# A change to a kernel

A Trainium2 kernel in raw Bass. Each change is traced through the code before it is run; then its result is given, and at the end why.

## The inputs

From the reference program:

~~~python
kernel_name = 'mk_gps_d1_gnn_r32_2ffeb4'
~~~

The reference program's inputs, by name, type and shape:

~~~text
x: float32 [512, 1024]
src: int32 [8192]
dst: int32 [8192]
L0_gnn_W_hh: float32 [2048, 1024]
L0_gnn_b_hh: float32 [1024]
L0_gnn_W_oo: float32 [2048, 1024]
L0_gnn_b_oo: float32 [1024]
L0_gnn_W_ho: float32 [2048, 1024]
L0_gnn_b_ho: float32 [1024]
L0_gnn_W_a: float32 [1024, 1]
L0_gnn_b_a: float32 [1]
L0_gnn_W_hn: float32 [2048, 1024]
L0_gnn_b_hn: float32 [1024]
L0_gnn_W_on: float32 [2048, 1024]
L0_gnn_b_on: float32 [1024]
L0_mix_w_qkv: float32 [1024, 3072]
L0_mix_b_qkv: float32 [3072]
L0_mix_w_proj: float32 [1024, 1024]
L0_mix_b_proj: float32 [1024]
L0_ffn_ln1_g: float32 [1024]
L0_ffn_ln1_b: float32 [1024]
L0_ffn_w1: float32 [128, 1024]
L0_ffn_b1: float32 [128]
L0_ffn_ln2_g: float32 [128]
L0_ffn_ln2_b: float32 [128]
L0_ffn_w2: float32 [1024, 128]
L0_ffn_b2: float32 [1024]
~~~

## The kernel

This version passes the check below. Parts that the changes do not touch are left out, as marked.

~~~python
import numpy as np
import concourse.bass as bass
from concourse import mybir
F32 = mybir.dt.float32
F32R = mybir.dt.float32r
BF16 = mybir.dt.bfloat16
FP16 = mybir.dt.float16
I32 = mybir.dt.int32
U32 = mybir.dt.uint32
ALU = mybir.AluOpType
ACT = mybir.ActivationFunctionType
AX = mybir.AxisListType
RMAX = bass.bass_isa.ReduceOp.max
RADD = bass.bass_isa.ReduceOp.add
P = 128
N = 512
# ... lines 17 to 22 left out
CW = 512
HALF = KT * CW // 2
# ... lines 25 to 27 left out
T_HO = (E - E_HH - E_OO) // P
T_OO = E_OO // P
T_RAW = T_HO + T_OO
NB = N // P
S_HO = T_HO + NB - 1
S_OO = T_OO + NB - 1
T_GATHERED = S_HO + S_OO
UT = T_GATHERED + E_HH // P
PLACE = 13
LN_EPS = 1e-5
# ... lines 38 to 50 stand in the diff
ROWS.update({c: [1, 2, 3] for c in (ON0, ON1, BON0, BON1)})
ROWS.update({c: [0, 1] for c in HH})
FIRST = {}
_n = 0
for _c in range(CHUNKS):
# ... lines 56 to 80 stand in the diff
    table_d = nc.dram_tensor("edge_tables", (2 * 2 * N, D), F32, kind="Internal").ap()
    table_tiles = table_d.rearrange("(b m p) d -> b m p d", m=MT, p=P)
    top_d = nc.dram_tensor("node_top", (MT, P, D), F32, kind="Internal").ap()
    mix_d = nc.dram_tensor("mix_out", (MT, P, D), F32, kind="Internal").ap()
# ... lines 85 to 90 left out
    def sb(name, shape, dt, at=None):
        size = int(np.prod(shape[1:])) * mybir.dt.size(dt)
        return nc.alloc_sbuf_tensor_at(name, shape, dt, offset=region(size) if at is None else at)
# ... lines 94 to 96 left out
    A_raw = sb("A_raw", [P, NB, N], F32, at_xT_lo)
# ... lines 98 to 140 left out
    at_q = region(8192)
    feat_src_hi = sb("feat_src_hi", [P, KT, E_HH], F32R, at_q)
    qT0 = sb("qT0", [P, 4, N], F32, at_q)
    above = sb("above", [P, 3, ET], F32, at_q)
    in_block = sb("in_block", [P, NB, T_RAW], F32, at_q + 768)
    counted = sb("counted", [P, NB, T_RAW], F32, at_q + 1760)
    placed = sb("placed", [P, NB, T_RAW], F32, at_q + 2752)
    position = sb("position", [P, T_RAW], F32, at_q + 3744)
    tile_no = sb("tile_no", [P, T_RAW], F32, at_q + 4000)
    place_no = sb("place_no", [P, T_RAW], F32, at_q + 4256)
    dst_1 = sb("dst_1", [P, T_RAW], F32, at_q + 4512)
    seg_ends = sb("seg_ends", [P, 2 * NB + 1], F32, at_q + 4768)
    seg_offset = sb("seg_offset", [P, 2 * NB], F32, at_q + 4832)
    seg_tiles = sb("seg_tiles", [P, 2 * NB], F32, at_q + 4864)
    first_tile = sb("first_tile", [P, NB, 2], F32, at_q + 4896)
# ... lines 156 to 162 stand in the diff
    g1_bc = sb("g1_bc", [P, D], F32, at_q)
    bb1_bc = sb("bb1_bc", [P, D], F32, at_q + 4096)
    oT_hi = [sb(f"oT_hi{k}", [P, N], F32R, (at_b + 8192, at_big + 40960)[k // 4] + 2048 * (k % 4))
             for k in range(KT)]
    oT_lo = [sb(f"oT_lo{k}", [P, N], F32R, (at_q, at_b)[k // 4] + 2048 * (k % 4)) for k in range(KT)]
# ... lines 168 to 184 left out
    bias_bc = sb("bias_bc", [P, CW], F32, at_bhl)
    at_run = region(4096)
    run = sb("running_max", [P, N], F32, at_run)
    m_bc = sb("max_bc", [P, N], F32, at_run + 2048)
# ... lines 189 to 199 left out
    src_i = sb("src_i", [P, ET], I32)
    dst_i = sb("dst_i", [P, ET], I32)
    src_f = sb("src_f", [P, UT], F32)
# ... lines 203 to 209 stand in the diff
    logit = sb("logit", [P, UT], F32)
    mx_e = sb("max_of_edge", [P, UT], F32)
    ex = sb("ex", [P, UT], F32)
# ... lines 213 to 228 left out
    bank_low = nc.alloc_psum_tensor("bank_low", [P, NB, CW], F32)
    bank_high = nc.alloc_psum_tensor("bank_high", [P, NB, CW], F32)
    bank = [t[:, i, :] for t in (bank_low, bank_high) for i in range(NB)]
# ... lines 232 to 237 left out
    bias_loaded = sem("bias_loaded")
    consts_ready = sem("consts_ready")
    dve_consts = sem("dve_consts")
    idx_ready = sem("idx_ready")
# ... lines 242 to 250 left out
    seeded = sem("seeded")
# ... lines 252 to 346 left out
    def use_of(kind, a, j):
        return USES.index((kind, a, j))
    def evac_no(c, i):
        return FIRST[c] + i + 1 - sum(len(ROWS[b]) for b in HH + (PR0, PR1) if b < c)
    bank_of, bank_free, owner = {}, {}, {}
    turn = 0
    for c in range(BON0):
        for i in range(len(ROWS[c])):
            if c in (HHB0, HHB1):
# ... lines 356 to 361 left out
    def was_read(c, i):
        if c in HH:
            return hh_read, 2 * (c == HHB1) + i + 1
        if c in (PR0, PR1):
            return x_added, MT * (c == PR1) + i + 1
        return evac_done, evac_no(c, i) + HEAD
    seeds = {}
    for c in BIASED:
        for i in range(len(ROWS[c])):
            pc, pi = bank_free[c, i]
            key = (c - 1, -1) if pc < c - 1 else (c - 1, len(ROWS[pc]) if pc in HH + (PR0, PR1) else pi)
            seeds.setdefault(key, []).append((c, i))
    seed_order = [row for key in sorted(seeds) for row in seeds[key]]
    def seed_no(c, i):
        return seed_order.index((c, i)) + 1
    def seeds_to(c):
        return sum(len(ROWS[b]) for b in BIASED if b < c)
    def stored_no(c):
        return sum(len(ROWS[b]) for b in STORED if b < c)
    block_cm = nc.Block()
    block = block_cm.__enter__()
    @block.sync
    def _(sp):
        def load_x(m):
# ... lines 386 to 395 stand in the diff
        def load_x_part(c):
            col = 0 if c == PR0 else CW
            if c == PR0:
                sp.wait_ge(oT_lo_done, KT)
            else:
                sp.wait_ge(x_added, MT)
            for m in range(MT):
                sp.dma_start(x_part[:, m, :], x[m, :, col:col + CW]).then_inc(x_part_loaded, 16)
# ... lines 404 to 409 left out
        sp.dma_start(w1_raw[:, :], w1).then_inc(w12_loaded, 16)
        sp.dma_start(w2_raw[:, :, :], w2).then_inc(w12_loaded, 16)
        for h in range(2):
            sp.wait_ge(w_lo_done, h + 1)
            load_half(1, h)
        for m in range(MT):
            sp.wait_ge(xn_ready, m + 1)
            sp.dma_start(xn_d[m], xn[:, m, :]).then_inc(xn_stored, 16)
        def load_next(c, h):
            sp.wait_ge(w_lo_done, 2 * (c - 1) + h + 1)
# ... lines 420 to 433 stand in the diff
                sp.wait_ge(prod_ready, FIRST[HN1] + HEAD)
                for m in range(MT):
                    sp.dma_start(xn_raw[:, m, :], xn_d[m]).then_inc(xnr_loaded, 16)
            if c in STORED:
                dram = mix_d if c in (PR0, PR1) else top_d
                col = 0 if c in (HN0, ON0, PR0) else CW
                for i, m in enumerate(ROWS[c]):
                    store((stored_no(c) + i) % 2, dram[m, :, col:col + CW], was_read(c, i))
            if c < ON1:
# ... lines 443 to 446 left out
        for s in range(2):
            sp.wait_ge(stage_stored[s], 16 * (stored_no(ON1 + 1) // 2))
        sp.wait_ge(xn_lo_done, KT)
        for m in range(MT):
            sp.dma_start(top[:, m, :], top_d[m]).then_inc(top_loaded, 16)
        for m in range(MT):
            sp.wait_ge(z_psum, m + 1)
            sp.dma_start(x2[:, m, :], mix_d[m]).then_inc(mix_loaded[m], 16)
        sp.wait_ge(z_psum, KT)
        sp.dma_start(g1_bc[:, :], ln1_g.partition_broadcast(P)).then_inc(bc_loaded, 16)
        sp.dma_start(bb1_bc[:, :], ln1_b.partition_broadcast(P)).then_inc(bc_loaded, 16)
        sp.dma_start(b2_bc[:, :], b2.partition_broadcast(P)).then_inc(bc_loaded, 16)
        sp.dma_start(b1_bc[:, :], b1.partition_broadcast(P)).then_inc(bc_loaded, 16)
        sp.dma_start(g2_bc[:, :], ln2_g.partition_broadcast(P)).then_inc(bc_loaded, 16)
        sp.dma_start(bb2_bc[:, :], ln2_b.partition_broadcast(P)).then_inc(bc_loaded, 16)
        for h in range(2):
            sp.wait_ge(prod_ready, FIRST[BON0] + 5 + HEAD)
            sp.dma_start(bhn1[:, h, :], wt[BHN1, :, h * HALF:(h + 1) * HALF]).then_inc(bhn1_loaded, 16)
        for j, m in enumerate(ORDER):
            sp.wait_ge(o_done, 2 * (j + 1))
            sp.dma_start(out[m], hbuf[:, m, :]).then_inc(out_stored, 16)
        sp.wait_ge(out_stored, 16 * MT)
    @block.gpsimd
    def _(pool):
# ... lines 471 to 500 left out
        for side, index in enumerate((src_i, dst_i)):
            for u in range(2):
                pool.indirect_dma_start(
                    feat_raw[:, side, u, :], None, xn_d.rearrange("m p d -> (m p) d"),
                    bass.IndirectOffsetOnAxis(ap=index[:, T_RAW + u:T_RAW + u + 1].bitcast(U32), axis=0),
# ... lines 506 to 508 left out
        def gather(t, dest, index, landed, op=ALU.bypass):
            nodes = 2 * N if t < S_HO else 4 * N
            pool.indirect_dma_start(
                dest, None, table_d[0:nodes, :],
                bass.IndirectOffsetOnAxis(ap=index[:, t:t + 1].bitcast(U32), axis=0), compute_op=op,
            ).then_inc(landed, 16)
        pool.wait_ge(idx_ready, 5)
        for t in range(T_GATHERED + LAG):
            if t == S_HO:
                for s in range(2):
                    pool.wait_ge(stage_stored[s], 16 * (TABLES * MT // 2))
            if t < T_GATHERED:
# ... lines 521 to 524 left out
                if t in ADDED_HERE:
                    n = ADDED_HERE.index(t)
# ... lines 527 to 530 left out
            if u >= 0 and u not in ADDED_HERE:
# ... lines 532 to 536 left out
        pool.partition_all_reduce(m_bc[:, :], run[:, :], P, RMAX).then_inc(max_done, 1)
# ... lines 538 to 542 left out
        for n, (m, which) in enumerate(POWERS):
            power(n)
            if which == "r2":
                pool.wait_ge(bc_loaded, 16 * 6)
                pool.wait_ge(x2_done, ORDER.index(m) + 1)
                pool.tensor_tensor(x2[:, m, :], x2[:, m, :], b2_bc[:, :], ALU.add).then_inc(xb_done, 1)
    @block.scalar
    def _(act):
        act.sem_inc(evac_done, HEAD)
        act.dma_start(src_i[:, :], src).then_inc(small_loaded, 16)
        act.dma_start(dst_i[:, :], dst).then_inc(small_loaded, 16)
# ... lines 554 to 559 stand in the diff
            ins.then_inc(act_step, 1)
            act.wait_ge(act_step, steps[0])
        def hi_half(c, h):
# ... lines 563 to 584 left out
                act.wait_ge(stage_stored[slot], free)
            act.activation(stage[:, slot, :], bank[b][:, :], ACT.Copy).then_inc(evac_done, 1)
        def seed(c, i):
            for nc_, ni in seeds.get((c, i), ()):
# ... lines 589 to 594 stand in the diff
                if c == 0:
                    transposed_hi(3)
                hi_half(c + 1, 1)
                seed(c, -1)
# ... lines 599 to 630 left out
        def attend(a, j):
            u = use_of("z", a, j)
            act.wait_ge(att_psum, 4 * a + j + 1)
            act.wait_ge(tmp_used, u - 1)
            act.activation(tmp[:, u % 2, :], bank[6 + j % 2][:, :], ACT.Copy).then_inc(zb_copied, 1)
            act.wait_ge(tmp_used, u + 1)
            act.activation(oT_hi[4 * a + j][:, :], qT[a][:, j, :], ACT.Copy).then_inc(oT_hi_done, 1)
        act.wait_ge(dve_consts, 2)
# ... lines 639 to 644 stand in the diff
            if c == K1:
# ... lines 646 to 659 stand in the diff
                if c in (K0, K1):
                    positive_part(c, i, use_of("k", int(c == K1), m), kbuf[:, m, :])
                elif c in (V0, V1):
                    act.wait_ge(prod_ready, n + 1 + HEAD)
                    act.activation(vbuf[:, m, :, 0:P], bank[bank_of[c, i]][:, :].rearrange("p (j e) -> p j e", j=4), ACT.Copy).then_inc(evac_done, 1)
                elif c in (Q0, Q1):
                    a = int(c == Q1)
                    pair = 4 * a + i
                    positive_part(c, i, use_of("q", a, i), qT[a][:, i, :], neg=nbq[:, pair:pair + 1], pos=bq_sb[:, pair:pair + 1])
                elif c in STORED and c not in (PR0, PR1):
# ... lines 670 to 678 stand in the diff
                    act.activation(xn_hi[k][:, :, :], xn_raw[:, :, k * P:(k + 1) * P], ACT.Copy).then_inc(xn_hi_done, 1)
        def exponents(n, a, b):
            act.wait_ge(ex_asked, n)
            act.activation(ex[:, a:b], ex[:, a:b], ACT.Exp).then_inc(ex_done, 1)
        hi_half(BON0, 1)
        exponents(1, 0, T_EARLY)
        exponents(2, T_EARLY, UT)
# ... lines 686 to 688 left out
        for b in range(NB):
# ... lines 690 to 719 left out
    @block.vector
    def _(dve):
        steps = [0]
        asked = [0]
        def step(ins):
            steps[0] += 1
            ins.then_inc(dve_step, 1)
            dve.wait_ge(dve_step, steps[0])
# ... lines 728 to 730 left out
            return asked[0]
        dve.memset(f32(sel8[64:128, :, :]), 0.0)
        dve.memset(ones16[:, :], 1.0)
# ... lines 734 to 739 stand in the diff
        dve.memset(f32(rz_hl[64:128, :]), 0.0)
        steps[0] += 1
        def normalise(m):
            dve.wait_ge(rstd_done, m + 1)
            v, y, a, r = (sm[:, i, m:m + 1] for i in range(4))
            step(dve.tensor_tensor(a, y, y, ALU.mult))
            step(dve.tensor_tensor(a, a, v, ALU.mult))
            step(dve.tensor_scalar(a, a, -0.5, 1.5, ALU.mult, ALU.add))
            step(dve.tensor_tensor(r, y, a, ALU.mult))
            dve.tensor_scalar(xn[:, m, :], x_in[:, m, :], mv[:, m, 0:1], r, ALU.subtract, ALU.mult).then_inc(xn_ready, 1)
# ... lines 750 to 755 left out
        def lo_half(c, h):
            hi, lo = w_half(c, h)
            dve.wait_ge(w_hi_done, 2 * c + h + 1)
            dve.tensor_tensor(lo, raw[:, h, :], f32(hi), ALU.subtract).then_inc(w_lo_done, 1)
# ... lines 760 to 766 left out
        def count_segments():
            dve.tensor_copy(src_f[:, T_GATHERED:UT], src_raw[:, T_RAW:ET])
            dve.tensor_copy(dst_f[:, T_GATHERED:UT], dst_raw[:, T_RAW:ET])
            dve.tensor_scalar(dst_1[:, :], dst_raw[:, 0:T_RAW], 1.0, None, ALU.add)
            for b in range(1, NB):
                last = dve.tensor_scalar(above[:, b - 1, :], dst_raw[:, :], float(b * P), None, ALU.is_ge)
            step(last)
            dve.tensor_scalar(in_block[:, 0, :], above[:, 0, 0:T_RAW], -1.0, 1.0, ALU.mult, ALU.add)
            for b in range(1, NB - 1):
                dve.tensor_tensor(in_block[:, b, :], above[:, b - 1, 0:T_RAW], above[:, b, 0:T_RAW], ALU.subtract)
            step(dve.tensor_copy(in_block[:, NB - 1, :], above[:, NB - 2, 0:T_RAW]))
            flat = in_block[:, :, :].rearrange("p b t -> p (b t)")
            step(dve.tensor_tensor_scan(counted[:, :, :].rearrange("p b t -> p (b t)"), flat, flat, 0.0, ALU.add, ALU.max))
            ends = seg_ends[:, 1:2 * NB + 1].rearrange("p (b k) -> p b k", k=2)
# ... lines 781 to 783 left out
            dve.tensor_tensor(seg_rows[:, :], seg_ends[:, 1:2 * NB + 1], seg_ends[:, 0:2 * NB], ALU.subtract).then_inc(seg_ready, 1)
        def place_edges():
            dve.wait_ge(seg_psum, 1)
            step(dve.tensor_scalar(seg_tiles[:, :], bank[7][:, 2 * NB:4 * NB], 1.0 / P, 63.5 / P, ALU.mult, ALU.add))
            step(dve.tensor_scalar(seg_tiles[:, :], seg_tiles[:, :], ROUND, None, ALU.add))
            step(dve.tensor_scalar(seg_tiles[:, :], seg_tiles[:, :], ROUND, None, ALU.subtract))
            for b in range(1, NB):
                step(dve.tensor_tensor(first_tile[:, b, :], first_tile[:, b - 1, :], seg_tiles[:, 2 * b - 2:2 * b], ALU.add))
            firsts = first_tile[:, :, :].rearrange("p b k -> p (b k)")
            step(dve.scalar_tensor_tensor(out=seg_offset[:, :], in0=firsts, scalar=float(P), in1=bank[7][:, 0:2 * NB], op0=ALU.mult, op1=ALU.add))
            step(dve.tensor_tensor(seg_offset[:, :], seg_offset[:, :], seg_ends[:, 0:2 * NB], ALU.subtract))
            for b in range(NB):
                for k, cols in enumerate((slice(0, T_HO), slice(T_HO, T_RAW))):
                    last = dve.scalar_tensor_tensor(out=placed[:, b, cols], in0=counted[:, b, cols], scalar=seg_offset[:, 2 * b + k:2 * b + k + 1],
                                                    in1=in_block[:, b, cols], op0=ALU.add, op1=ALU.mult)
# ... lines 799 to 802 left out
            step(dve.tensor_scalar(tile_no[:, :], position[:, :], 1.0 / P, -64.5 / P, ALU.mult, ALU.add))
            step(dve.tensor_scalar(tile_no[:, :], tile_no[:, :], ROUND, None, ALU.add))
            step(dve.tensor_scalar(tile_no[:, :], tile_no[:, :], ROUND, None, ALU.subtract))
            step(dve.scalar_tensor_tensor(out=place_no[:, :], in0=tile_no[:, :], scalar=-float(P), in1=position[:, :], op0=ALU.mult, op1=ALU.add))
        def spread(ap, n, w):
            return ap.unsqueeze(2).broadcast_to([P, n, w])
        def along(ap, n, w):
            return ap.unsqueeze(1).broadcast_to([P, n, w])
        def place_rows(t, n):
            cols = slice(t, t + n)
            first, w, values = (0, S_HO, ho_values[:, cols]) if t < T_HO else (S_HO, S_OO, oo_values[:, t - T_HO:t - T_HO + n])
            same = same_tile[:, 0:n, 0:w]
            dve.tensor_tensor(hot_place[:, cols, :], along(one_up, n, P), spread(place_no[:, cols], n, P), ALU.is_equal).then_inc(place_ready, 1)
            step(dve.tensor_tensor(same, along(iota[:, first:first + w], n, w), spread(tile_no[:, cols], n, w), ALU.is_equal))
            dve.tensor_tensor(values[:, :, 0, :], same, spread(src_raw[:, cols], n, w), ALU.mult).then_inc(place_ready, 1)
# ... lines 818 to 823 stand in the diff
                    if b == 1:
                        ins = dve.tensor_scalar(block_f[:, first:first + w], iota[:, first:first + w], edge, None, ALU.is_ge)
                    else:
# ... lines 827 to 833 stand in the diff
                dve.tensor_copy(src_f[:, cols], bank[6][:, at:at + w])
# ... lines 835 to 842 stand in the diff
        statistics(1)
        lo_first(0)
        transposed_lo(0)
# ... lines 846 to 853 left out
        lo_half(1, 0)
        transposed_lo(3)
        dve.wait_ge(small_loaded, 16 * 5)
        dve.tensor_scalar(nbq[:, :], bq_sb[:, :], -1.0, None, ALU.mult).then_inc(dve_consts, 1)
# ... lines 858 to 862 left out
        for n, w in enumerate((w1_raw[:, :], w2_flat)):
            dve.tensor_reduce(wsum[:, n:n + 1], w, AX.X, ALU.add, apply_absolute_value=True).then_inc(wsum_done, 1)
        lo_half(1, 1)
        lo_half(2, 0)
# ... lines 867 to 869 left out
        step(dve.tensor_scalar(wmean[:, :], wtot[:, :], 1.0 / (H * D), 1e-5, ALU.mult, ALU.max))
        step(dve.reciprocal(wscale[:, :], wmean[:, :]))
        step(dve.tensor_scalar(wback[:, :], wmean[:, :], 1.0 / 127.0, None, ALU.mult))
        for t in range(0, 2 * PLACE, PLACE):
            place_rows(t, PLACE)
        lo_half(2, 1)
        lo_half(3, 0)
# ... lines 877 to 879 left out
        for n, (w, dest) in enumerate(((w1_raw[:, :], w1T[:, :, :].rearrange("p k h -> p (k h)")), (w2_flat, w2T[:, :]))):
            step(dve.tensor_scalar(wq_tmp[:, :], w, wscale[:, n:n + 1], ROUND, ALU.mult, ALU.add))
            step(dve.tensor_scalar(wq_tmp[:, :], wq_tmp[:, :], ROUND + 1.0, ROUND - 1.0, ALU.min, ALU.max))
            ins = dve.tensor_scalar(dest, wq_tmp[:, :], ROUND, None, ALU.subtract)
            ins.then_inc(wq_done, 1)
            dve.wait_ge(wq_done, n + 1)
# ... lines 886 to 900 stand in the diff
            if t in ADDED_HERE:
                n = ADDED_HERE.index(t)
                dve.wait_ge(src_landed[s], landed)
                dve.wait_ge(dst_landed[s], landed)
                dve.tensor_tensor(row, row, dst_rows[:, n % SECOND, :], ALU.add).then_inc(row_added_here, 1)
                catch_up()
                dve.wait_ge(row_added_here, n + 1)
            else:
                catch_up()
                dve.wait_ge(dst_landed[s], landed)
            dve.scalar_tensor_tensor(out=row, in0=row, scalar=0.0, in1=wa_bc[:, :], op0=ALU.max, op1=ALU.mult,
# ... lines 912 to 914 left out
        def catch_up():
            if behind:
                take_max(behind.pop())
        def mask_others(t):
            w, nodes = (P, one_up) if t < T_GATHERED else (N, iota[:, :])
            dve.tensor_scalar(other[:, t % 2, 0:w], nodes, dst_f[:, t:t + 1], NEG, ALU.not_equal, ALU.mult).then_inc(edge_mask, 1)
        def take_max(t):
            k = order_of_max[0] = order_of_max[0] + 1
            dve.wait_ge(edge_mask, k)
            if t < T_GATHERED:
                dve.wait_ge(edge_dot, t + 1)
# ... lines 926 to 932 stand in the diff
        order_of_max = [0]
        next_tile = [0]
        def edge_work(c, h):
            for _ in range(TILES.get(c, (0, 0))[h]):
                edge_tile(next_tile[0])
                next_tile[0] += 1
# ... lines 939 to 945 left out
        def hh_logits(half, i):
            c = (HHB0, HHB1)[half]
            catch_up()
            dve.wait_ge(prod_ready, FIRST[c] + i + 1 + HEAD)
            dve.scalar_tensor_tensor(out=other[:, i, :], in0=bank[bank_of[c, i]][:, :], scalar=0.0,
                                     in1=wa_bc[:, half * CW:(half + 1) * CW], op0=ALU.max, op1=ALU.mult,
                                     accum_out=logit_hh[:, half, i:i + 1]).then_inc(hh_read, 1)
            dve.wait_ge(hh_read, 2 * half + i + 1)
        def finish_hh():
            dve.wait_ge(hh_read, 4)
            catch_up()
            step(dve.tensor_tensor(logit[:, T_GATHERED:UT], logit_hh[:, 0, :], logit_hh[:, 1, :], ALU.add))
            for t in (T_GATHERED, T_GATHERED + 1):
# ... lines 959 to 964 stand in the diff
            lo_half(c, 1)
            edge_work(c, 0)
            lo_half(c + 1, 0)
            edge_work(c, 1)
        def add_kq(kind, a, j):
            u = use_of(kind, a, j)
            n_exp = {("k", 0): 0, ("k", 1): 4, ("q", 0): 8, ("q", 1): 12}[kind, a] + j
            dest = kbuf[:, j, :] if kind == "k" else qT[a][:, j, :]
            dve.wait_ge(kq_exp_done, n_exp + 1)
            dve.tensor_tensor(dest, dest, tmp[:, u % 2, :], ALU.add).then_inc(tmp_used, 1)
# ... lines 975 to 981 left out
        def attend(a, j):
            u = use_of("z", a, j)
            dve.wait_ge(zb_copied, 4 * a + j + 1)
            dve.tensor_tensor(qT[a][:, j, :], bank[4 + j % 2][:, :], tmp[:, u % 2, :], ALU.mult).then_inc(tmp_used, 1)
            dve.wait_ge(oT_hi_done, 4 * a + j + 1)
            dve.tensor_tensor(oT_lo[4 * a + j][:, :], qT[a][:, j, :], f32(oT_hi[4 * a + j][:, :]), ALU.subtract).then_inc(oT_lo_done, 1)
        def invert_den(a):
            dve.wait_ge(den8_psum, a + 1)
            if a:
                dve.wait_ge(att_psum, 4)
            step(dve.tensor_scalar(rz, bank[7][0:8, :], 1e-8, None, ALU.add))
            step(dve.reciprocal(rz, rz))
            step(dve.tensor_copy(rz_hl[64:72, :], rz))
            dve.tensor_tensor(rz_hl[96:104, :], rz, f32(rz_hl[64:72, :]), ALU.subtract).then_inc(rz_done, 1)
        def take_maxima(first, end):
# ... lines 997 to 1011 stand in the diff
        def add_x(c, i):
            s, b = stored_no(c) + i, bank_of[c, i]
            dve.wait_ge(prod_ready, FIRST[c] + i + 1 + HEAD)
            dve.wait_ge(x_part_loaded, 16 * MT * (1 + int(c == PR1)))
# ... lines 1016 to 1054 stand in the diff
            if c == LAST_EDGES:
# ... lines 1056 to 1062 stand in the diff
        lo_half(BON0, 1)
        def exponents(a, b):
            cols = slice(a, b)
            dve.wait_ge(mx_gathered, b + 2)
            step(dve.tensor_scalar(mx_e[:, cols], mx_e[:, cols], ba_sb[:, 0:1], None, ALU.add))
            step(dve.scalar_tensor_tensor(out=ex[:, cols], in0=logit[:, cols], scalar=ba_sb[:, 0:1], in1=mx_e[:, cols], op0=ALU.add, op1=ALU.subtract))
            dve.tensor_scalar(ex[:, cols], ex[:, cols], 0.0, None, ALU.min).then_inc(ex_asked, 1)
            dve.wait_ge(ex_done, 1 if a == 0 else 2)
            step(dve.tensor_copy(ex16[:, cols], ex[:, cols]))
            step(dve.tensor_copy(ex_hi[:, cols], ex16[:, cols]))
            step(dve.tensor_tensor(ex_lo[:, cols], ex[:, cols], ex_hi[:, cols], ALU.subtract))
        def hot_rows(t, s):
            if t >= 2:
                dve.wait_ge(hot_used, t - 1)
            w, nodes = (P, one_up) if t < T_GATHERED else (N, iota[:, :])
            dve.tensor_scalar(hot_src[:, s, :], iota[:, :], src_f[:, t:t + 1], None, ALU.is_equal).then_inc(hot_done, 1)
            dve.tensor_scalar(hot_hi[:, s, 0:w], nodes, dst_f[:, t:t + 1], ex_hi[:, t:t + 1], ALU.is_equal, ALU.mult).then_inc(hot_done, 1)
            dve.tensor_scalar(hot_lo[:, s, 0:w], nodes, dst_f[:, t:t + 1], ex_lo[:, t:t + 1], ALU.is_equal, ALU.mult).then_inc(hot_done, 1)
        def hot_tiles(first, end):
            for t in range(first, end):
                hot_rows(t, t % 2)
        exponents(0, T_EARLY)
        late = UT - T_EARLY
        for t in range(late):
            hot_rows(t, t % 2)
            take_maximum(T_EARLY + t, thrown_away[:, t % 2, :])
        exponents(T_EARLY, UT)
        hot_tiles(late, late + 4)
        for h in range(2):
            dve.wait_ge(w_hi_done, 2 * BON1 + h + 1)
            hi, lo = w_half(BON1, h)
            for part in range(2):
                cols = slice(part * HALF // 2, (part + 1) * HALF // 2)
                ins = dve.tensor_tensor(lo[:, cols], raw[:, h, cols], f32(hi[:, cols]), ALU.subtract)
# ... lines 1097 to 1101 left out
        for b in range(NB):
# ... lines 1103 to 1105 left out
            dve.tensor_scalar(A_raw[:, b, :], A_raw[:, b, :], rden[:, b:b + 1], None, ALU.mult).then_inc(A_scaled, 1)
# ... lines 1107 to 1114 left out
        def finish_rows(j):
            m = ORDER[j]
            for c in range(2):
                q = 2 * j + c
                cols = slice(c * CW, (c + 1) * CW)
                dve.wait_ge(prod_ready, FIRST[BON0] + q + 1 + HEAD)
                dve.tensor_tensor(top[:, m, cols], bank[q % 3][:, :], top[:, m, cols], ALU.add).then_inc(bot_evac, 1)
                dve.wait_ge(mix_loaded[m], 16)
                dve.wait_ge(bot_evac, q + 1)
                step(dve.scalar_tensor_tensor(out=x2[:, m, cols], in0=top[:, m, cols], scalar=0.0, in1=x2[:, m, cols],
                                              op0=ALU.max, op1=ALU.add))
                ins = dve.bn_stats(stats[:, m, c, :], x2[:, m, cols])
# ... lines 1127 to 1131 left out
        def quantise(h, amax_col, scale_col, back_col, m, which, dest):
            step(dve.tensor_reduce(small(amax_col, m), h, AX.X, ALU.max, apply_absolute_value=True))
            step(dve.tensor_scalar(small(amax_col, m), small(amax_col, m), 1e-5, None, ALU.max))
            step(dve.reciprocal(small(scale_col, m), small(amax_col, m)))
            step(dve.tensor_scalar(small(scale_col, m), small(scale_col, m), 127.0, None, ALU.mult))
            dve.tensor_scalar(small(back_col, m), small(amax_col, m), wback[:, which:which + 1], None, ALU.mult)
            step(dve.tensor_scalar(h, h, small(scale_col, m), ROUND, ALU.mult, ALU.add))
            return dve.tensor_scalar(dest, h, ROUND + 127.0, ROUND, ALU.min, ALU.subtract)
        def asked_no(m, which):
            return MT + POWERS.index((m, which)) + 1
        def norm_in(j):
# ... lines 1143 to 1146 left out
            dve.scalar_tensor_tensor(out=hbuf[:, m, :], in0=x2[:, m, :], scalar=mv[:, m, 0:1], in1=g1_bc[:, :],
                                     op0=ALU.subtract, op1=ALU.mult).then_inc(x2_done, 1)
        def norm_again(j):
            m = ORDER[j]
            rstd_wait(asked_no(m, "r1"))
            step(dve.tensor_tensor(small(2, m), small(1, m), small(1, m), ALU.mult))
            ask(dve.tensor_scalar(small(2, m), small(2, m), mv[:, m, 1:2], LN_EPS, ALU.mult, ALU.add))
        def quantise_in(j):
# ... lines 1155 to 1157 left out
            step(dve.tensor_tensor(small(3, m), small(3, m), small(1, m), ALU.mult))
            dve.wait_ge(x2_done, j + 1)
            step(dve.scalar_tensor_tensor(out=h, in0=h, scalar=small(3, m), in1=bb1_bc[:, :], op0=ALU.mult, op1=ALU.add))
            quantise(h, 4, 5, 6, m, 0, q8[m][:, :]).then_inc(q_ready, 1)
        def hidden(j):
            m = ORDER[j]
            dve.wait_ge(y_psum, j + 1)
            dve.scalar_tensor_tensor(out=y1[m][:, :], in0=bank[5][:, 0:H], scalar=small(6, m), in1=b1_bc[:, :], op0=ALU.mult,
                                     op1=ALU.add).then_inc(y_read, 1)
        def norm_hidden(j):
# ... lines 1168 to 1173 left out
            step(dve.scalar_tensor_tensor(out=yn, in0=y, scalar=mv2[:, m, 0:1], in1=g2_bc[:, :], op0=ALU.subtract, op1=ALU.mult))
        def quantise_hidden(j):
# ... lines 1176 to 1178 left out
            step(dve.scalar_tensor_tensor(out=yn, in0=yn, scalar=small(9, m), in1=bb2_bc[:, :], op0=ALU.mult, op1=ALU.add))
            quantise(yn, 10, 11, 12, m, 1, q2[m][:, :]).then_inc(q2_ready, 1)
        def mlp_out(j):
            m = ORDER[j]
            dve.wait_ge(xb_done, j + 1)
            for c in range(2):
                col = slice(c * CW, (c + 1) * CW)
                dve.wait_ge(o_psum, 2 * j + c + 1)
                dve.scalar_tensor_tensor(out=hbuf[:, m, col], in0=bank[7 if c == 0 else 3][:, :], scalar=small(12, m),
                                         in1=x2[:, m, col], op0=ALU.mult, op1=ALU.add).then_inc(o_done, 1)
# ... lines 1189 to 1220 left out
    @block.tensor
    def _(pe):
# ... lines 1223 to 1241 left out
        def half_product(b, c, h, m, lhs, start, stop, each_k=None):
            hi, lo = w_half(c, h)
            for k in range(4 * h, 4 * h + 4):
                if each_k:
                    each_k(k)
                cols = slice((k % 4) * CW, (k % 4 + 1) * CW)
                pair = (lhs[0][k][:, m * P:(m + 1) * P], lhs[1][k][:, m * P:(m + 1) * P], hi[:, cols], lo[:, cols])
                last = split_product(bank[b][:, :], [pair], start and k % 4 == 0, stop and k % 4 == 3)
            return last
        def half_product_q(b, c, h, i):
            hi, lo = w_half(c, h)
            pairs = []
            for k in range(4 * h, 4 * h + 4):
                cols = slice((k % 4) * CW + i * P, (k % 4) * CW + (i + 1) * P)
                pairs.append((hi[:, cols], lo[:, cols], xT_hi[:, k, :], xT_lo[:, k, :]))
# ... lines 1257 to 1265 left out
        def chunk_product(c, lhs, before=None):
            for h in range(2):
                pe.wait_ge(w_lo_done, 2 * c + h + 1)
                for i, m in enumerate(ROWS[c]):
# ... lines 1270 to 1272 left out
                    if c in (Q0, Q1):
                        last = half_product_q(b, c, h, i)
                    else:
                        last = half_product(b, c, h, m, lhs, h == 0 and c not in BIASED and c not in (HHB0, HHB1),
                                            h == 1 and c not in (HHT0, HHT1), before if i == 0 else None)
# ... lines 1278 to 1283 left out
                    if (c, h, i) in DEN8:
                        den8(DEN8[c, h, i])
                    for a, j in ATTEND.get((c, h, i), ()):
                        attend(a, j)
        def transpose_feat(side):
            pe.wait_ge(feat_gathered, 64)
            if not side:
                pe.wait_ge(idx_ready, 6)
# ... lines 1292 to 1305 left out
        def count_rows():
# ... lines 1307 to 1309 left out
            pe.matmul(bank[7][:, 0:2 * NB], before16[:, :], seg_rows[:, :], start=True, stop=True)
            pe.matmul(bank[7][:, 2 * NB:4 * NB], ones16[:, :], seg_rows[:, :], start=True, stop=True).then_inc(seg_psum, 1)
        def sort_edges():
            pe.wait_ge(place_ready, 3 * (T_HO // PLACE + 1))
            for t in range(T_RAW):
                values = ho_values[:, t] if t < T_HO else oo_values[:, t - T_HO]
                out = bank[6][:, 0:2 * S_HO] if t < T_HO else bank[6][:, 2 * S_HO:2 * T_GATHERED]
                last = pe.matmul(out, hot_place[:, t, :], values.rearrange("p v t -> p (v t)"), start=t in (0, T_HO), stop=t in (T_HO - 1, T_RAW - 1))
# ... lines 1318 to 1337 left out
        def kv_product(a):
            pe.wait_ge(tmp_used, use_of("k", a, 3) + 1)
            pe.wait_ge(evac_done, evac_no((V0, V1)[a], 3) + HEAD)
# ... lines 1341 to 1344 left out
            for j in range(4):
                cols = slice(j * P, (j + 1) * P)
                for m in range(MT):
                    last = pe.matmul(bank[6 + j // 2][:, (j % 2) * 256:(j % 2) * 256 + P + 1], kbuf[:, m, cols], vbuf[:, m, j, :],
# ... lines 1349 to 1360 left out
        def attend(a, j):
            n = 4 * a + j
            if j == 0:
                pe.wait_ge(rz_done, a + 1)
                pe.wait_ge(kvb_done, 8)
                if a == 0:
                    pe.wait_ge(wqT_done, 2)
            if j >= 2:
                pe.wait_ge(tmp_used, use_of("z", a, j - 2) + 1)
            if n >= 2:
                pe.wait_ge(zb_copied, n - 1)
            pe.matmul(bank[4 + j % 2][:, :], kvb[:, n, :], qT[a][:, j, :], start=True, stop=True)
            pe.matmul(bank[6 + j % 2][:, :], sel8[64:128, j, :], rz_hl[64:128, :], start=True, stop=True).then_inc(att_psum, 1)
        def free(c, i):
            if c in BIASED:
                pe.wait_ge(seeded, seed_no(c, i))
# ... lines 1377 to 1383 left out
        for c in range(TABLES, BON0):
            if c == HHT0:
                pe.wait_ge(feat_lo_done, 4)
            if c == HHB0:
                pe.wait_ge(feat_lo_done, 8)
            lhs = {PR0: oT, PR1: oT, HHT0: feat_src, HHT1: feat_src, HHB0: feat_dst, HHB1: feat_dst}.get(c, xT)
            chunk_product(c, lhs, (lambda k: pe.wait_ge(oT_lo_done, k + 1)) if c == PR0 else None)
            if c == HHB1:
                transpose_mlp_weights()
# ... lines 1393 to 1403 stand in the diff
        for t in range(T_GATHERED, UT):
            pe.wait_ge(hot_done, 3 * (t + 1))
            for b in range(NB):
# ... lines 1407 to 1410 left out
        pe.wait_ge(evac_done, evac_no(ON1, 2) + HEAD)
        pe.wait_ge(evac_done, evac_no(HN1, 0) + HEAD)
        for b in range(NB):
            pe.wait_ge(A_scaled, b + 1)
            for s in range(MT):
                last = pe.transpose(bank[s][:, b * P:(b + 1) * P], A_raw[:, b, s * P:(s + 1) * P], ident[:, :])
                if b == NB - 1:
# ... lines 1418 to 1493 left out
def kernel(**inputs):
# ... lines 1495 to 1528 left out
    laid = {
# ... lines 1530 to 1533 left out
        "bias_rows": np.stack(rows).reshape(len(BIASED), 1, CW),
# ... lines 1535 to 1552 left out
~~~

## The check

Each version is built for the chip and then run in the instruction-level simulator with its race detector on. The run must end, and the outputs must be finite and agree with the reference within bounds. A version can fail by a data race, a semaphore race, a deadlock, NaN or inf, wrong values, a read of memory that it has not written, or a refusal by the build. The simulator fills memory that was never written with NaN and refuses most reads of bytes that still belong to an earlier tile.

## Change 1, to the kernel above

~~~diff
--- before.py
+++ after.py
@@ -38,13 +38,13 @@
 ROUND = 12582912.0
 NEG = -3.0e38
 TABLES = 8
-(HHT0, HHB0, HHT1, HHB1, K0, V0, K1, V1, Q0, Q1, HN0, PR0, PR1, HN1, ON0, ON1,
+(HHT0, HHB0, HHT1, HHB1, K0, V0, K1, V1, Q0, Q1, HN0, ON0, PR0, PR1, HN1, ON1,
  BON0, BON1, BHN0, BHN1) = range(TABLES, TABLES + 20)
 CHUNKS = TABLES + 20
-WEIGHTS = [2, 3, 0, 1, 6, 7, 4, 5, 8, 9, 10, 11, 12, 14, 16, 17, 18, 19, 13, 22, 23, 15, 20, 21, 24, 25, 26, 27]
+WEIGHTS = [2, 3, 0, 1, 6, 7, 4, 5, 8, 9, 10, 11, 12, 14, 16, 17, 18, 19, 13, 20, 22, 23, 15, 21, 24, 25, 26, 27]
 BIAS_ROW = {2: 0, 3: 1, 6: 2, 7: 3, HHT0: 4, HHT1: 5, K0: 6, HN0: 7, V0: 8, HN1: 9, K1: 10, V1: 11, ON0: 12, ON1: 13, PR0: 14, PR1: 15}
 BIASED = sorted(BIAS_ROW)
-STORED = list(range(TABLES)) + [HN0, PR0, PR1, HN1, ON0, ON1]
+STORED = list(range(TABLES)) + [HN0, ON0, PR0, PR1, HN1, ON1]
 HH = (HHT0, HHB0, HHT1, HHB1)
 ROWS = {c: list(range(MT)) for c in range(CHUNKS)}
 ROWS.update({c: [0] for c in (HN0, HN1, BHN0, BHN1)})
@@ -56,25 +56,26 @@
     FIRST[_c] = _n
     _n += len(ROWS[_c])
 RING = 3
-TILES = {4: (0, 1), 5: (3, 2), 6: (3, 2), 7: (2, 3), HHT0: (2, 1), HHB0: (1, 1), HHT1: (1, 2), HHB1: (1, 1),
-         K0: (3, 2), V0: (3, 2), K1: (3, 3), V1: (2, 3), Q0: (3, 2), Q1: (5, 2), HN0: (2, 0), PR0: (4, 3)}
+TILES = {4: (0, 1), 5: (2, 3), 6: (2, 3), 7: (2, 3), HHT0: (2, 1), HHB0: (1, 1), HHT1: (2, 1), HHB1: (1, 2),
+         K0: (3, 2), V0: (3, 2), K1: (4, 2), V1: (3, 2), Q0: (4, 2), Q1: (4, 2), HN0: (2, 0), ON0: (4, 2)}
 assert sum(map(sum, TILES.values())) == T_GATHERED
-LAST_EDGES = PR0
-MAXIMA = {ON0: (0, 18), ON1: (18, 36)}
-T_EARLY = 36
+LAST_EDGES = ON0
+MAXIMA = {PR1: (0, 24), ON1: (24, 56)}
+T_EARLY = 56
 SLOTS = 8
 LAG = 2
 SECOND = 2
-LOADED = 4
-ADDED_HERE = [t for t in range(T_GATHERED) if t % 2]
+PACKED = 12
+WORDS = (T_GATHERED + PACKED - 1) // PACKED
+ADDED_HERE = [t for t in range(T_GATHERED) if t % 3]
 HEAD = 4
 ORDER = [1, 2, 3, 0]
 POWERS = [(ORDER[j], r) for j, r in ((0, "r1"), (0, "r2"), (1, "r1"), (1, "r2"), (0, "r3"), (2, "r1"), (2, "r2"), (1, "r3"),
                                      (3, "r1"), (3, "r2"), (2, "r3"), (3, "r3"))]
-USES = [("k", a, j) for a in range(2) for j in range(4)] + [("q", 0, j) for j in range(4)] + [("z", 0, j) for j in range(4)] + \
-       [("q", 1, j) for j in range(4)] + [("z", 1, j) for j in range(4)]
-ATTEND = {(Q1, 1, 0): [(0, 0), (0, 1)], (Q1, 1, 1): [(0, 2), (0, 3)], (PR0, 0, 1): [(1, 0), (1, 1)], (PR0, 0, 2): [(1, 2), (1, 3)]}
-DEN8 = {(Q1, 0, 2): 0, (HN0, 1, 0): 1}
+USES = [("k", a, j) for a in range(2) for j in range(4)] + [("q", a, j) for a in range(2) for j in range(4)] + \
+       [("z", a, j) for a in range(2) for j in range(4)]
+ATTEND = {(HN0, 1, 0): [(0, 0), (0, 1)], (ON0, 0, 0): [(0, 2), (0, 3)], (ON0, 1, 0): [(1, 0), (1, 1)], (ON0, 1, 2): [(1, 2), (1, 3)]}
+DEN8 = {(Q1, 1, 0): 0, (ON0, 0, 1): 1}
 KV_AT = {(K1, 0, 0): 0, (Q0, 0, 0): 1}
 def build(nc, x, src, dst, wt, bias_rows, bq, w_a, b_a, ln1_g, ln1_b, w1, b1, ln2_g, ln2_b, w2, b2, out):
     xn_d = nc.dram_tensor("xn_scratch", (MT, P, D), F32, kind="Internal").ap()
@@ -156,7 +157,7 @@
     seg_rows = sb("seg_rows", [P, 2 * NB], FP16, at_q + 4928)
     same_tile = sb("same_tile", [P, PLACE, S_HO], FP16, at_q + 4960)
     dst_sorted = sb("dst_sorted", [P, T_GATHERED], F32, at_q + 6400)
-    block_f = sb("block_f", [P, T_GATHERED], F32, at_q + 6688)
+    block_f = sb("block_f", [P, WORDS * PACKED], F32, at_q + 6688)
     src_raw = sb("src_raw", [P, ET], F32, at_q + 6976)
     dst_raw = sb("dst_raw", [P, ET], F32, at_q + 7232)
     AT_hi = sb("AT_hi", [P, MT, N], F32R, at_q)
@@ -203,7 +204,9 @@
     dst_f = sb("dst_f", [P, UT], F32)
     src_row = sb("src_row", [P, T_GATHERED], I32)
     dst_row = sb("dst_row", [P, T_GATHERED], I32)
-    block_i = sb("block_i", [P, T_GATHERED], I32)
+    weight4 = sb("weight4", [P, PACKED], F32)
+    block_w = sb("block_w", [P, WORDS], F32)
+    block_i = sb("block_i", [P, WORDS], I32)
     den = sb("den", [P, NB], F32)
     rden = sb("rden", [P, NB], F32)
     logit_hh = sb("logit_hh", [P, 2, 2], F32)
@@ -386,10 +389,6 @@
             sp.dma_start(x_in[:, m, :], x[m]).then_inc(x_loaded[m], 16)
         def load_half(c, h):
             sp.dma_start(raw[:, h, :], wt[WEIGHTS[c], :, h * HALF:(h + 1) * HALF]).then_inc(raw_loaded[h], 16)
-        def load_bias(c):
-            if c in BIASED:
-                sp.wait_ge(seeded, seeds_to(c)) if seeds_to(c) else None
-                sp.dma_start(bias_bc[:, :], bias_rows[BIAS_ROW[c], 0].partition_broadcast(P)).then_inc(bias_loaded, 16)
         def store(slot, dram, ready):
             sp.wait_ge(*ready)
             sp.dma_start(dram, stage[:, slot, :]).then_inc(stage_stored[slot], 16)
@@ -420,14 +419,12 @@
             load_half(c, h)
         for c in range(TABLES):
             load_next(c + 2, 0)
-            load_bias(c + 1)
             for m in range(MT):
                 store(m % 2, table_tiles[2 * (c // 4) + 1 - c % 4 // 2, m, :, (c % 2) * CW:(c % 2 + 1) * CW], was_read(c, m))
             load_next(c + 2, 1)
         for c in range(TABLES, BON0):
             if c < ON1:
                 load_next(c + 2, 0)
-            load_bias(c + 1)
             if c in (PR0, PR1):
                 load_x_part(c)
             if c == HN1:
@@ -554,6 +551,9 @@
         act.dma_start(bq_sb[:, :], bq).then_inc(small_loaded, 16)
         act.dma_start(ba_sb[:, :], b_a.partition_broadcast(P)).then_inc(small_loaded, 16)
         act.dma_start(wa_bc[:, :], w_a.partition_broadcast(P)).then_inc(small_loaded, 16)
+        def load_bias(n):
+            act.dma_start(bias_bc[:, :], bias_rows[BIAS_ROW[BIASED[n]], 0].partition_broadcast(P)).then_inc(bias_loaded, 16)
+        load_bias(0)
         steps = [0]
         def step(ins):
             steps[0] += 1
@@ -589,6 +589,9 @@
                 act.wait_ge(bias_loaded, 16 * (BIASED.index(nc_) + 1))
                 act.wait_ge(*was_read(*bank_free[nc_, ni]))
                 act.activation(bank[bank_of[nc_, ni]][:, :], bias_bc[:, :], ACT.Copy).then_inc(seeded, 1)
+                if (nc_, ni) == seed_order[seeds_to(nc_ + 1) - 1] and nc_ != BIASED[-1]:
+                    act.wait_ge(seeded, seeds_to(nc_ + 1))
+                    load_bias(BIASED.index(nc_) + 1)
         def four_tables(i):
             for c in range(4 * i, 4 * i + 4):
                 hi_half(c + 1, 0)
@@ -639,6 +642,9 @@
         for c in range(TABLES, BON0):
             if c == HHT0:
                 split_feat(1)
+            if c == ON0:
+                for j in range(2, 4):
+                    attend(0, j)
             hi_half(c + 1, 0)
             if c == K0:
                 copy_mlp_weights()
@@ -646,14 +652,8 @@
                 copy_kv(0)
             if c == Q0:
                 copy_kv(1)
-            if c == PR0:
-                for j in range(4):
-                    attend(1, j)
             if c != ON1:
                 hi_half(c + 1, 1)
-            if c == Q1:
-                for j in range(4):
-                    attend(0, j)
             seed(c, -1)
             for i, m in enumerate(ROWS[c]):
                 n = FIRST[c] + i
@@ -670,9 +670,13 @@
                     s = stored_no(c) + i
                     evac_stage(n, s % 2, 16 * (s // 2), bank_of[c, i])
                 seed(c, i)
+                if (c, i) in ((HN0, 0), (ON0, 0), (ON0, 2)):
+                    a, j = int(c == ON0), 2 * int((c, i) == (ON0, 2))
+                    attend(a, j)
+                    attend(a, j + 1)
             if c in HH + (PR0, PR1):
                 seed(c, len(ROWS[c]))
-            if c == ON0:
+            if c == ON1:
                 act.wait_ge(xnr_loaded, 16 * MT)
                 act.wait_ge(edge_dot, T_GATHERED)
                 for k in range(KT):
@@ -734,6 +738,8 @@
         dve.memset(first_tile[:, 0, 0:1], 0.0)
         dve.memset(first_tile[:, 0, 1:2], float(S_HO))
         dve.memset(seg_ends[:, 0:1], 0.0)
+        for i in range(PACKED):
+            dve.memset(weight4[:, i:i + 1], float(4 ** i))
         dve.memset(zeros[:, :], 0.0).then_inc(dve_consts, 1)
         dve.memset(run[:, :], NEG).then_inc(dve_step, 1)
         dve.memset(ks8[:, :], 0.0)
@@ -818,6 +824,7 @@
             dve.tensor_tensor(values[:, :, 1, :], same, spread(dst_1[:, cols], n, w), ALU.mult).then_inc(place_ready, 1)
             dve.wait_ge(place_ready, 3 * (t // PLACE + 1))
         def read_places():
+            dve.memset(block_f[:, T_GATHERED:], 0.0)
             for k, (first, w) in enumerate(((0, S_HO), (S_HO, S_OO))):
                 for b in range(1, NB):
                     edge = first_tile[:, b, k:k + 1]
@@ -827,7 +834,6 @@
                         ins = dve.scalar_tensor_tensor(out=block_f[:, first:first + w], in0=iota[:, first:first + w], scalar=edge,
                                                        in1=block_f[:, first:first + w], op0=ALU.is_ge, op1=ALU.add)
                     step(ins)
-            dve.tensor_copy(block_i[:, :], block_f[:, :]).then_inc(idx_ready, 1)
             dve.wait_ge(place_psum, 1)
             for k, (first, w) in enumerate(((0, S_HO), (S_HO, S_OO))):
                 cols, at = slice(first, first + w), 2 * first
@@ -835,8 +841,13 @@
                 dve.tensor_scalar(src_row[:, cols], bank[6][:, at:at + w], float(2 * k * N), None, ALU.add).then_inc(idx_ready, 1)
                 step(dve.tensor_scalar(dst_sorted[:, cols], bank[6][:, at + w:at + 2 * w], 1.0, None, ALU.mult))
                 dve.tensor_scalar(dst_row[:, cols], dst_sorted[:, cols], 1.0, float((2 * k + 1) * N - 1), ALU.max, ALU.add).then_inc(idx_ready, 1)
-            dve.scalar_tensor_tensor(out=dst_f[:, 0:T_GATHERED], in0=block_f[:, :], scalar=-float(P), in1=dst_sorted[:, :],
+            dve.scalar_tensor_tensor(out=dst_f[:, 0:T_GATHERED], in0=block_f[:, 0:T_GATHERED], scalar=-float(P), in1=dst_sorted[:, :],
                                      op0=ALU.mult, op1=ALU.add).then_inc(idx_ready, 1)
+            digits = block_f[:, :].rearrange("p (w i) -> p w i", i=PACKED)
+            dve.wait_ge(idx_ready, 5)
+            step(dve.tensor_tensor(digits, digits, along(weight4[:, :], WORDS, PACKED), ALU.mult))
+            step(dve.tensor_reduce(block_w[:, :], digits, AX.X, ALU.add))
+            dve.tensor_copy(block_i[:, :], block_w[:, :]).then_inc(idx_ready, 1)
             dve.wait_ge(idx_ready, 6)
         statistics(0)
         normalise(0)
@@ -886,15 +897,16 @@
         lo_half(3, 1)
         lo_half(4, 0)
         read_places()
-        block_of = {}
-        def load_blocks(t):
-            cols = block_i[0:1, t:t + LOADED]
-            _, values = nc.values_load_multi_w_load_instructions(cols, engines=[mybir.EngineType.DVE], min_val=0, max_val=NB - 1)
-            block_of.update(zip(range(t, t + LOADED), values))
+        block_words = []
+        def load_blocks():
+            block_words.clear()
+            for first in range(0, WORDS, 3):
+                _, values = nc.values_load_multi_w_load_instructions(block_i[0:1, first:first + 3], engines=[mybir.EngineType.DVE],
+                                                                     min_val=0, max_val=4 ** PACKED - 1)
+                block_words.extend(values)
+        def block_of(t):
+            return (block_words[t // PACKED] >> (2 * (t % PACKED))) & (NB - 1)
         def edge_tile(t):
-            if t % LOADED == 0:
-                catch_up()
-                load_blocks(t)
             s, landed = t % SLOTS, 16 * (t // SLOTS + 1)
             mask_others(t)
             row = rows[:, s, :]
@@ -926,7 +938,7 @@
             w = P if t < T_GATHERED else N
             best = run[:, :]
             if t < T_GATHERED:
-                best = run[:, :].rearrange("p (b n) -> p b n", n=P)[:, bass.ds(block_of[t], 1), :].rearrange("p b n -> p (b n)")
+                best = run[:, :].rearrange("p (b n) -> p b n", n=P)[:, bass.ds(block_of(t), 1), :].rearrange("p b n -> p (b n)")
             dve.scalar_tensor_tensor(out=best, in0=other[:, t % 2, 0:w], scalar=logit[:, t:t + 1], in1=best,
                                      op0=ALU.add, op1=ALU.max).then_inc(edge_max, 1)
             dve.wait_ge(edge_max, k)
@@ -959,6 +971,7 @@
                 mask_others(t)
             for t in (T_GATHERED, T_GATHERED + 1):
                 take_max(t)
+        load_blocks()
         dve.wait_ge(consts_ready, 5)
         split_feat(0)
         for c in range(4, TABLES):
@@ -997,15 +1010,14 @@
             if first == 0:
                 dve.wait_ge(max_done, 1)
                 dve.sem_inc(mx_gathered, 2)
+                load_blocks()
             for t in range(first, end):
                 take_maximum(t, other[:, t % 2, :])
         def take_maximum(t, thrown_away):
             w, nodes, best = N, iota[:, :], m_bc[:, :]
             if t < T_GATHERED:
-                if t % LOADED == 0:
-                    load_blocks(t)
                 w, nodes = P, one_up
-                best = m_bc[:, :].rearrange("p (b n) -> p b n", n=P)[:, bass.ds(block_of[t], 1), :].rearrange("p b n -> p (b n)")
+                best = m_bc[:, :].rearrange("p (b n) -> p b n", n=P)[:, bass.ds(block_of(t), 1), :].rearrange("p b n -> p (b n)")
             dve.wait_ge(mx_gathered, t + 1)
             dve.scalar_tensor_tensor(out=thrown_away[:, 0:w], in0=nodes, scalar=dst_f[:, t:t + 1], in1=best,
                                      op0=ALU.is_equal, op1=ALU.mult, accum_out=mx_e[:, t:t + 1]).then_inc(mx_gathered, 1)
@@ -1016,39 +1028,42 @@
             dve.wait_ge(stage_stored[s % 2], 16 * (s // 2))
             dve.tensor_tensor(stage[:, s % 2, :], bank[b][:, :], x_part[:, i, :], ALU.add).then_inc(x_added, 1)
         for c in range(TABLES, ON1 + 1):
+            lo_half(c, 1)
+            if c == ON0:
+                for j in range(4):
+                    attend(0, j)
+            edge_work(c, 0)
             if c == HHT0:
                 split_feat(1)
-            lo_half(c, 1)
+            if c in (HHT1, K0):
+                for i in range(2):
+                    hh_logits(int(c == K0), i)
             if c == K0:
                 finish_hh()
                 dve.memset(kvb[:, :, :], 0.0).then_inc(kv_cleared, 1)
                 dve.memset(vbuf[:, :, :, P:P + 1], 1.0).then_inc(kv_cleared, 1)
-            edge_work(c, 0)
+            if c in (V0, V1):
+                for j in range(4):
+                    add_kq("k", int(c == V1), j)
+            if c == Q1:
+                for j in range(4):
+                    add_kq("q", 0, j)
             if c == K1:
                 spread_ks(0)
             if c == Q0:
                 spread_ks(1)
-            if c == Q1:
+            if c == HN0:
                 invert_den(0)
-            if c == PR0:
-                invert_den(1)
-            lo_half(c + 1, 0)
-            if c == Q1:
-                for j in range(4):
-                    attend(0, j)
             if c == PR0:
                 for j in range(4):
                     attend(1, j)
+            if c == HN0:
+                for j in range(4):
+                    add_kq("q", 1, j)
+            lo_half(c + 1, 0)
+            if c == ON0:
+                invert_den(1)
             edge_work(c, 1)
-            if c in (HHB0, HHB1):
-                for i in range(2):
-                    hh_logits(int(c == HHB1), i)
-            if c in (K0, K1):
-                for j in range(4):
-                    add_kq("k", int(c == K1), j)
-            if c in (Q0, Q1):
-                for j in range(4):
-                    add_kq("q", int(c == Q1), j)
             if c in (PR0, PR1):
                 for i in range(MT):
                     add_x(c, i)
@@ -1056,7 +1071,7 @@
                 catch_up()
             if c in MAXIMA:
                 take_maxima(*MAXIMA[c])
-            if c == ON0:
+            if c == ON1:
                 for k in range(KT):
                     dve.wait_ge(xn_hi_done, k + 1)
                     dve.tensor_tensor(xn_lo[k][:, :, :], xn_raw[:, :, k * P:(k + 1) * P], f32(xn_hi[k][:, :, :]), ALU.subtract).then_inc(xn_lo_done, 1)
@@ -1393,11 +1408,14 @@
         pe.wait_ge(tmp_used, use_of("z", 1, 3) + 1)
         for s in range(MT):
             pe.matmul(bank[4 + s][:, :], zeros[:, :], iota[:, :], start=True, stop=True)
+        block_words = []
+        for first in range(0, WORDS, 3):
+            _, values = nc.values_load_multi_w_load_instructions(block_i[0:1, first:first + 3], engines=[mybir.EngineType.PE],
+                                                                 min_val=0, max_val=4 ** PACKED - 1)
+            block_words.extend(values)
         for t in range(T_GATHERED):
-            if t % LOADED == 0:
-                cols = block_i[0:1, t:t + LOADED]
-                _, block_of = nc.values_load_multi_w_load_instructions(cols, engines=[mybir.EngineType.PE], min_val=0, max_val=NB - 1)
-            out = bank_high[:, bass.ds(block_of[t % LOADED], 1), :].rearrange("p b n -> p (b n)")
+            block = (block_words[t // PACKED] >> (2 * (t % PACKED))) & (NB - 1)
+            out = bank_high[:, bass.ds(block, 1), :].rearrange("p b n -> p (b n)")
             pe.wait_ge(hot_done, 3 * (t + 1))
             pe.matmul(out, hot_hi[:, t % 2, 0:P], hot_src[:, t % 2, :], start=False, stop=True, skip_group_check=True)
             pe.matmul(out, hot_lo[:, t % 2, 0:P], hot_src[:, t % 2, :], start=False, stop=True, skip_group_check=True).then_inc(hot_used, 1)
~~~

### Trace

1. Inventory.
 - Chunk order: ON0 moves ahead of PR0. WEIGHTS, STORED, TILES, LAST_EDGES, MAXIMA, T_EARLY, ADDED_HERE, USES, ATTEND and DEN8 follow.
 - SBUF: `block_f` is padded to WORDS*PACKED, `block_i` shrinks, and `weight4` and `block_w` are new.
 - SP: `load_bias` is removed. ACT gets it, on `bias_bc`, `bias_loaded` and `seeded`.
 - ACT: attend calls move, and the xn_hi split moves to ON1.
 - DVE: `weight4` memsets, packing in `read_places`, `load_blocks`/`block_of`, and moved hh_logits, add_kq, invert_den and attend.
 - PE: block words are loaded once before the edge accumulation.

2. Counts. The new TILES give 16 through chunk 7, then 3+2+3+3=11 (27), 5+5+6+5=21 (48), 6+6=12 (60), 2 (62) and 6 (68). The old table also totals 68. So WORDS=(68+11)//12=6 and the padded `block_f` is 72 floats = 288 bytes. From at_q+6688 it ends at 6976, exactly where `src_raw` starts, so there is no overlap.

3. Are packed words exact? A digit is at most 3, so a word is at most 4^12-1=16777215, below 2^24. The Trainium skill (VectorE) gives fp32 internals exact below 2^24, and every partial sum is smaller. Word 5 holds t=60..67 plus four pads, zeroed by `dve.memset(block_f[:, T_GATHERED:], 0.0)`. `weight4` is fully written by twelve memsets. t=0 decodes word 0 shift 0; t=35 decodes word 2 shift 22; t=67 decodes word 5 shift 14. All are right.

4. Does the packing clobber `block_f` before `dst_f` reads it? The idx_ready increments are now src_row, dst_row, src_row, dst_row, dst_f (5), block_i (6). `dve.wait_ge(idx_ready, 5)` stands before the in-place multiply. Pool's `wait_ge(idx_ready, 5)` still covers all four row tables. PE's wait of 6 covers `block_i` and the last use of the at_q scratch before feature data lands there. The multiply and reduce are each stepped.

5. Registers: DVE loads words 0..2 and 3..5 after `wait_ge(idx_ready, 6)`, and again at first==0 in PR1. `(word >> s) & (NB-1)` bounds the index to 0..3. Whether the builder infers that range, and has registers enough, is not shown.

6. Bias loads. load_bias(0) fetches row 2 at the start; seed waits use 16*(index+1). After the last seed of a chunk ACT waits `seeded` for that chunk's total, then overwrites `bias_bc`, so every read is complete. Seed keys grow with the chunk, so the chunk's last seed is last in `seed_order`. Each increment of 16 precedes the next load, so no two are in flight. ON1 is the last and loads nothing. What earlier user shares at_bhl is in left-out lines.

7. WEIGHTS: ON0 20, PR0 22, PR1 23, HN1 15, ON1 21; each pairs with its former row. BIAS_ROW is keyed by name.

8. Could the later add_kq block ACT? Take K0: ACT's tmp use u=2 needs tmp_used 1, which DVE gives in V0. DVE gets there through lo_half(V0,1), whose hi half ACT made before its K0 rows. The same holds for K1/V1 and Q0/Q1. kv_product(1) at (Q0,0,0) needs tmp_used 8, given in V1, before DVE's spread_ks(1).

9. hh_logits delayed: seeding K0 needs hh_read 1, which DVE now gives in HHT1 after lo_half(HHT1,1) and two edge tiles. ACT made that hi half in HHB0 before its trailing seed. K0's last seeds likewise need hh_read from DVE in K0, behind lo_half(K0,1), which is also already supplied.

10. Is Q1/HN0 a cycle? ACT positive_part for q1, j=2 (u=14) needs tmp_used 13, from DVE in HN0 after invert_den(0). That needs den8(0), at (Q1,1,0). PE gets there with Q0's banks evacuated and q0 added by DVE in Q1; it needs no Q1 evacuation. No cycle forms.

11. Attention a=0: u=16..19. PE attend(0,0) follows HN0. ACT copies, then waits for tmp_used 17. DVE gives 17 in ON0 after lo_half(ON0,1), whose hi half ACT did in HN0. PE (ON0,0,0) runs j=2 after tmp_used 17 and j=3 after 18. ACT takes them at ON0's start, before hi_half(PR0,0), and DVE does not need PR0 weights until later. It drains.

12. Attention a=1: den8(1) at (ON0,0,1), DVE invert_den(1) after lo_half(PR0,0), PE attend(1,0) at (ON0,1,0). ACT's wait for tmp_used 21 is met by DVE in PR0, whose lo_half(PR0,1) needs only hi_half(PR0,1), made before ACT's ON0 rows. For bank 4 reuse, `rz_done` 2 follows DVE's four a=0 reads; for bank 6, zb_copied 3 covers ACT. Bank 7 under den8(1) rests on left-out waits.

13. Stage slots: HN0 s=32, ON0 33..35, PR0 36..39, PR1 40..43, HN1 44, ON1 45..47. ON0's third row waits for store 33. SP reaches that store after load_next(PR1,0), which needs lo_half(PR0,0); DVE supplies it without any ON0 store. PR0's adds wait 16*18 and upward per slot, matching.

14. ADDED_HERE now has 45 tiles. Pool at t=4 (n=2) needs tile 1 added; t=7 (n=4) needs tile 4, which needs tile 3's accumulate, issued at Pool t=5. t=10 needs tile 7, behind tile 6, issued at t=8. No cycle. The Pool wait lines are left out.

15. Maxima: PR1 does 0..23, ON1 24..55, the late loop 56..69; waits t+1 against a count of t+2 hold. exponents(0,56) waits for 58. Edges end in ON0, so max_done can arrive before PR1. The remaining hot_tiles calls are left out; those printed cover 0..17.

16. The xn split at ON1: xn_raw was requested in HN1, edge_dot 68 was reached in ON0, and DVE waits xn_hi_done without holding anything ACT needs there. PE's evac wait for ON1 stands.

17. Weighing: no printed line yields a fault. The riskiest new access is the in-place overwrite of `block_f`, closed by `dve.wait_ge(idx_ready, 5)`. Residual risks are an early user of at_bhl, register or range handling, and hidden hot_tiles bounds. The forecast is a pass.

Verdict before the run: it passes the check (chance of passing: 75 in 100).

### Result

The version passed the check. It also gave the right result on a Trainium2 chip.

## Why change 1 passed

A near version deadlocked:

~~~text
DeadlockException: Deadlock detected!
simulate(): machine quiescent with 48 timeline(s) still parked — deadlock:
  core 0 I-1082: parked on SemWait { wait: SyncWait { sync_type: semaphore, id: 112, ant_name: Some("rstd_asked"), wait_mode: sem_ge_imm, wait_value: Some(5), wait_reg: None }, receive_overhead_ns: 35 }
  core 0 I-1701: parked on SemWait { wait: SyncWait { sync_type: semaphore, id: 163, ant_name: Some("tmp_used"), wait_mode: sem_ge_imm, wait_value: Some(23), wait_reg: None }, receive_overhead_ns: 8 }
[cut]
~~~

From that version to this one:

~~~diff
--- before.py
+++ after.py
@@ -1056,6 +1056,6 @@
                 invert_den(0)
             if c == PR0:
-                attend(1, 0)
-                attend(1, 1)
+                for j in range(4):
+                    attend(1, j)
             if c == HN0:
                 for j in range(4):
@@ -1064,7 +1064,4 @@
             if c == ON0:
                 invert_den(1)
-            if c == PR0:
-                attend(1, 2)
-                attend(1, 3)
             edge_work(c, 1)
             if c in (PR0, PR1):
~~~

The fragile place is attention for a=1, split across two chunks. ACT issues `attend(a, j)` inside ON0, after row 2 for j=2 and 3. DVE issues its half in PR0. `("z", 1, 2)` is use 22, so ACT's `act.wait_ge(tmp_used, u + 1)` asks for 23. In the order of the code, only after that wait does ACT reach c=PR0 and `hi_half(c + 1, 0)`, which makes PR1's first hi half.

In this version DVE runs `for j in range(4): attend(1, j)` before `lo_half(c + 1, 0)`. Up to there the only hi half it needs is PR0's second, which ACT made before its ON0 rows, so `tmp_used` reaches 24.

The near version put `attend(1, 2)` and `attend(1, 3)` after `lo_half(c + 1, 0)`. DVE then waits on `w_hi_done` for PR1's half while ACT waits for use 22's product: a cycle. The message prints `tmp_used` with `wait_value: Some(23)`; among the printed waits only ACT's for j=2 asks that value, so I-1701 is likely ACT. The DVE side of the pair is not among the lines shown. The parked `rstd_asked` 5 is likely a follower.

The rule comes from the code: each engine meets its waits in program order, and no engine may need a product that stands behind its own wait.

The trace in hindsight. The forecast was right. Step 12 decided it: DVE in PR0 "needs only hi_half(PR0,1), made before ACT's ON0 rows". It names only the wait for 21; the wait for 23, where the near version broke, and the one for 24 are not followed, nor is it said that all four attends precede `lo_half(c + 1, 0)`.

One detail is false: step 6 says that load_bias(0) fetches row 2, but `BIASED[0]` is chunk 2 and `BIAS_ROW` maps it to row 0 of `bias_rows`; nothing in the verdict turns on it. Recounted: 68 tiles, 45 added here, uses 20 to 23 for a=1, stage slots 32 to 47.

Step 6's seed order and at_bhl, step 10's Q1 evacuation and `positive_part`, step 12's bank 7, step 14's Pool waits and step 15's hot tiles rested on left-out lines. The pass settles for this run the doubts about registers, index range and early use of at_bhl.

To carry over. When consumer calls move across a chunk boundary on one engine, follow every semaphore value the partner engine waits for, the last as well as the first, and check that nothing placed before the matching increment needs work the partner issues only after that wait.
